# A change to a kernel

A Trainium2 kernel in raw Bass. Each change is traced through the code before it is run; then its result is given, and at the end why.

## The inputs

From the reference program:

~~~python
kernel_name = 'mk_seq_postln_d1_jaxref_r4_25c299'
_drawn_inputs = setup_inputs
def setup_inputs(seed: int=0):
    np.random.seed(seed)
    _w = jnp.asarray
    def _L0_attn_setup():
        import jax, jax.numpy as jnp
        import numpy as np
        EPS = 1.1920929e-07
        NUM_HEADS = 16
        SOFTCAP = 50.0
        def rms_norm(x):
            return x * jax.lax.rsqrt(jnp.mean(x * x, axis=-1, keepdims=True) + EPS)
        key = jax.random.key(seed)
        ks = jax.random.split(key, 5)
        B, S, D = (2, 512, 256)
        x = jax.random.normal(ks[0], (B, S, D), dtype=jnp.float32)
        w_q = jax.random.normal(ks[1], (D, D), dtype=jnp.float32) * 0.02
        w_k = jax.random.normal(ks[2], (D, D), dtype=jnp.float32) * 0.02
        w_v = jax.random.normal(ks[3], (D, D), dtype=jnp.float32) * 0.02
        w_o = jax.random.normal(ks[4], (D, D), dtype=jnp.float32) * 0.02
        return {'x': x, 'w_q': w_q, 'w_k': w_k, 'w_v': w_v, 'w_o': w_o}
    _L0_attn_in = _L0_attn_setup()
    def _L0_ffn_setup():
        import jax, jax.numpy as jnp
        import numpy as np
        EMB = 256
        FF = 4 * EMB
        def _ternary(w):
            scale = jnp.maximum(jnp.mean(jnp.abs(w)), 1e-08)
            w_t = jnp.clip(jnp.round(w / scale), -1.0, 1.0)
            return w + jax.lax.stop_gradient(w_t - w)
        key = jax.random.key(seed)
        kx, k1, k2, kb1, kb2 = jax.random.split(key, 5)
        x = jax.random.normal(kx, (4, 512, EMB), dtype=jnp.float32)
        lim1 = 1.0 / np.sqrt(EMB)
        lim2 = 1.0 / np.sqrt(FF)
        W1 = jax.random.uniform(k1, (FF, EMB), jnp.float32, -lim1, lim1)
        b1 = jax.random.uniform(kb1, (FF,), jnp.float32, -lim1, lim1)
        W2 = jax.random.uniform(k2, (EMB, FF), jnp.float32, -lim2, lim2)
        b2 = jax.random.uniform(kb2, (EMB,), jnp.float32, -lim2, lim2)
        return {'x': x, 'W1': W1, 'b1': b1, 'W2': W2, 'b2': b2}
    _L0_ffn_in = _L0_ffn_setup()
    _d = {'L0_attn_x': _L0_attn_in['x'], 'L0_attn_w_q': _L0_attn_in['w_q'], 'L0_attn_w_k': _L0_attn_in['w_k'], 'L0_attn_w_v': _L0_attn_in['w_v'], 'L0_attn_w_o': _L0_attn_in['w_o'], 'L0_ffn_W1': _L0_ffn_in['W1'], 'L0_ffn_b1': _L0_ffn_in['b1'], 'L0_ffn_W2': _L0_ffn_in['W2'], 'L0_ffn_b2': _L0_ffn_in['b2']}
    _x0 = _d['L0_attn_x']
    _d['L0_attn_x'] = jax.random.normal(jax.random.fold_in(jax.random.key(seed), 1), (4, 1024, 256), dtype=_x0.dtype)
    del _x0
    return _d
def setup_inputs(seed=0):
    import zlib
    import numpy as np
    out = dict(_drawn_inputs(seed))
    spreads = {}
    factors = {'L0_attn_w_q': 5.643,
     'L0_attn_w_k': 5.554,
     'L0_attn_w_v': 4.208,
     'L0_attn_w_o': 4.227,
     'L0_ffn_b1': 23.418,
     'L0_ffn_b2': 64.0}
    for name, (base, spread) in spreads.items():
        noise = np.random.default_rng([zlib.crc32(name.encode()), seed]).standard_normal(out[name].shape)
        drawn = base * np.exp(spread * noise) if base else spread * noise
        out[name] = jnp.asarray(drawn.astype(out[name].dtype))
    for name, factor in factors.items():
        out[name] = (out[name] * factor).astype(out[name].dtype)
    return out
~~~

## The kernel

This version passes the check below. Parts that the changes do not touch are left out, as marked.

~~~python
from contextlib import ExitStack
import concourse.bass as bass
from concourse import mybir
FP32, FP16, INT32 = mybir.dt.float32, mybir.dt.float16, mybir.dt.int32
ACT = mybir.ActivationFunctionType
ALU = mybir.AluOpType
AX = mybir.AxisListType
BATCH, SEQ, DIM = 4, 1024, 256
HEADS, HEAD_DIM, FF = 16, 16, 1024
SOFTCAP = 50.0
RMS_EPS, LN_EPS = 1.1920929e-07, 1e-05
P = 128
TILES = SEQ // P
CHUNK = 512
CT = CHUNK // P
GROUP_HEADS = 4
HGS = HEADS // GROUP_HEADS
UNITS = 2 * HGS
KT = DIM // P
FT = FF // P
GROUP = 1024
SIDE_BANKS = 3
def steps_of(half):
    steps = []
    for kt in range(CT * half):
        steps.append(([[(h, kt, (h % 2) * 512, 512, 0) for h in (2 * g, 2 * g + 1)] for g in range(2)], None))
    d = CT * half
    steps.append(([[(h, d, (h % 2) * 512, 512, 0) for h in (2 * g, 2 * g + 1)] for g in range(2)],
                  (2, 512, 1, 0)))
    steps.append(([[x for h in (2 * g, 2 * g + 1) for x in ((h, d + 1, (h % 2) * 512, 384, 128),
                                                           (h, d + 3, (h % 2) * 512 + 384, 128, 384))]
                   for g in range(2)], (2, 512, 2, 384)))
    steps.append(([[(h, d + 2, (h % 2) * 512 + (h // 2) * 256, 256, 256) for h in range(4)]], (4, 256, 1, 0)))
    return steps
STEPS = [steps_of(0), steps_of(1)]
UNIT_STEPS = [len(s) for s in STEPS]
UNIT_GROUPS = [sum(len(g) for g, _ in s) for s in STEPS]
UNIT_MASKS = [sum(len(g) for g, m in s if m) for s in STEPS]
def before_unit(per_half, u):
    return sum(per_half[v // HGS] if v < UNITS else 0 for v in range(u)) if u < UNITS else HGS * sum(per_half)
BATCH_STEPS, BATCH_GROUPS, BATCH_MASKS = (HGS * sum(x) for x in (UNIT_STEPS, UNIT_GROUPS, UNIT_MASKS))
SIDE_JOBS = ("w_qkv", "w_o", "b2", "h_scale", "t_mean", "w1", "w2",
             "fin", "prep_q", "prep_k", "xt", "qk", "v", "yt", "wo", "x1t", "f1", "f2")
def plan(kind):
    out = []
    if kind == "end":
        out += [("mask", UNITS - 1, UNIT_STEPS[1] - 1, -1), ("attend", UNITS - 1, UNIT_STEPS[1] - 1, -1),
                ("copy", UNITS - 1, -1), ("gelu", 0, -1), ("split", 0, 0, -1), ("fin", UNITS - 1, -1)]
        for t in range(CT + 2):
            if t < CT:
                out.append(("yt", 1, t, -1))
            if 0 < t <= CT:
                out.append(("wo", 1, t - 1, -1))
            if t < CT:
                out.append(("f2", 0, t, -1))
                if t + 1 < CT:
                    out.append(("split", 0, t + 1, -1))
            if t > 1:
                out += [("x1t", 1, t - 2, -1), ("f1", 1, t - 2, -1, 0), ("f1", 1, t - 2, -1, 1)]
        out.append(("gelu", 1, -1))
        for t in range(CT):
            out += [("split", 1, t, -1)]
            if t:
                out.append(("f2", 1, t - 1, -1))
        return out + [("f2", 1, CT - 1, -1)]
    for u in range(UNITS):
        half, hg = divmod(u, HGS)
        n = UNIT_STEPS[half]
        slots = {(s, w): [] for s in range(n) for w in (0, 1)}
        post1 = None if kind == "first" and half == 0 else (1 - half, hg, -1 if half == 0 else 0)
        post2 = None if kind == "first" else (half, hg, -1)
        if hg == 0 and post2:
            out.append(("gelu", half, -1))
        before = (u - 1, UNIT_STEPS[(u - 1) // HGS] - 1, 0) if u else (UNITS - 1, UNIT_STEPS[1] - 1, -1)
# ... lines 75 to 79 left out
        nxt = [] if kind == "last" and u == UNITS - 1 else [("prep_q", u + 1), ("prep_k", u + 1, 0)]
        if nxt and HGS <= u + 1 < UNITS:
            nxt.append(("prep_k", u + 1, 1))
        pair = None
# ... lines 84 to 86 left out
            pair = (2 + hg, 0)
        if half == 0:
            slots[0, 0] += nxt[:1]
            if post1:
                slots[1, 0].append(("yt", *post1))
                slots[1, 1].append(("wo", *post1))
            slots[1, 0] += nxt[1:]
            if post2:
                slots[0, 0].append(("split", *post2))
                slots[1, 0].append(("f2", *post2))
            if post1:
                slots[2, 0].append(("x1t", *post1))
                slots[2, 1] += [("f1", *post1, a) for a in (0, 1)]
            if pair:
                slots[0, 0] += [("xt", *pair, 0), ("xt", *pair, 1)]
                slots[1, 1] += [(k, *pair, t) for t in (0, 1) for k in ("qk", "v")] + [("norm", *pair)]
            if kind == "first":
                slots[2, 1] += [[("w_o",), ("b2",)],
                                [("h_sum",), ("h_scale",), ("t_sum", 0), ("t_mean", 0), ("t_sum", 1), ("t_mean", 1)],
                                [("t_make", 0), ("w1", 0), ("w1", 1)],
                                [("t_make", 1), ("w2", 0), ("w2", 1)]][hg]
        else:
            slots[1, 1].append(("yt", *post1))
            if post2:
                slots[1, 1].append(("split", *post2))
                slots[2, 1].append(("f2", *post2))
            slots[2, 1].append(("wo", *post1))
            if pair:
                slots[1, 0] += [("xt", *pair, 0), ("xt", *pair, 1)]
                slots[2, 0] += [("qk", *pair, 0), ("v", *pair, 0)]
                slots[3, 0] += [("qk", *pair, 1), ("v", *pair, 1), ("norm", *pair)]
            slots[4, 0] += [("x1t", *post1)] + nxt[:1]
            slots[4, 1] += [("f1", *post1, 0)]
            slots[5, 0] += nxt[1:]
            slots[5, 1] += [("f1", *post1, 1)]
        for s in range(n):
            out.append(("softmax", u, s))
            if s + 1 < n:
# ... lines 125 to 135 left out
PLANS = {k: plan(k) for k in ("first", "middle", "last", "end")}
PROLOGUE = ([("w_qkv", w) for w in range(3)]
            + [x for p in (0, 1) for x in (("xt", p, 0, 0), ("xt", p, 0, 1), ("qk", p, 0, 0), ("v", p, 0, 0),
                                           ("qk", p, 0, 1), ("v", p, 0, 1), ("norm", p, 0))]
            + [("prep_q", 0), ("prep_k", 0, 0), ("scores", 0, 0)])
LINKS = {"fin": 1, "norm": 14, "wo": 4, "f2": 2, "split": 1, "h_scale": 4, "t_mean": 1, "t_make": 1}
PAIRS = TILES // 2
def kind_of(b):
    return {0: "first", BATCH - 1: "last", BATCH: "end"}.get(b, "middle") if isinstance(b, int) else "middle"
def counted(events, weigh):
    return sum(weigh(e) for e in events)
class Count:
    def __init__(self, weigh):
        self.weigh = weigh
        self.prologue = counted(PROLOGUE, weigh)
        self.first = counted(PLANS["first"], weigh)
        self.middle = counted(PLANS["middle"], weigh)
        self.last = counted(PLANS["last"], weigh)
    def batch(self, b):
        if isinstance(b, int):
            done = [0, self.first]
            for _ in range(1, BATCH - 1):
                done.append(done[-1] + self.middle)
            done.append(done[-1] + self.last)
            return self.prologue + done[b]
        return b * self.middle + (self.prologue + self.first - self.middle)
    def before(self, b, i):
        return self.batch(b) + counted(PLANS[kind_of(b)][:i], self.weigh)
def of(*names):
    return lambda e: int(e[0] in names)
SIDE = Count(of(*SIDE_JOBS))
LINK = Count(lambda e: LINKS.get(e[0], 0))
PAIR = Count(of("norm"))
GELUS = Count(of("gelu"))
LN = Count(of("wo", "f2"))
OUTS = Count(of("f2"))
WOS = Count(of("wo"))
SPLITS = Count(of("split"))
SUMS = Count(of("h_sum", "t_sum", "t_make"))
COPIES = Count(of("copy"))
def build(nc, x, w_q, w_k, w_v, w_o, W1, b1, W2, b2, out):
# ... lines 177 to 179 left out
    with ctx:
        def sb(name, shape, dt=FP32):
            return ctx.enter_context(nc.sbuf_tensor(name, shape, dt))
        def sem(name):
            return ctx.enter_context(nc.semaphore(name))
# ... lines 185 to 190 left out
        b2_all = sb("b2_all", [P, DIM])
# ... lines 192 to 194 left out
        minus_half = sb("minus_half", [P, 1])
        tern = sb("tern", [P, 2, 4])
        h_scale = sb("h_scale", [P, 6])
# ... lines 198 to 201 left out
        ssq = sb("ssq", [P, 64])
        rms = sb("rms", [P, 2, 64])
        newton = sb("newton", [P, 64])
# ... lines 205 to 215 left out
        x_res = sb("x_res", [P, 2, DIM])
        z = sb("z", [P, 3, DIM])
        stats = sb("stats", [P, 6])
        mean_var = sb("mean_var", [P, 2])
        var_eps = sb("var_eps", [P, 1])
        inv_std = sb("inv_std", [P, 1])
        x1 = sb("x1", [P, 2, DIM])
        x1_parts = sb("x1_parts", [P, 2, 2, DIM], FP16)
        x1_b2 = sb("x1_b2", [P, CT, DIM])
# ... lines 225 to 227 left out
        y_out = sb("y_out", [P, 2, DIM])
# ... lines 229 to 238 left out
        scores = ctx.enter_context(nc.psum_tensor("scores", [P, 2, GROUP], FP32))
        attended = ctx.enter_context(nc.psum_tensor("attended", [P, CHUNK], FP32))
        side = [ctx.enter_context(nc.psum_tensor(f"side{i}", [P, 512], FP32)) for i in range(SIDE_BANKS)]
# ... lines 242 to 249 left out
        y_out_free = [sem("y_out_free0"), sem("y_out_free1")]
# ... lines 251 to 255 left out
        side_drained = sem("side_drained")
        linked = sem("linked")
# ... lines 258 to 266 left out
        var_ready = sem("var_ready")
        inv_std_ready = sem("inv_std_ready")
        x1_ready = sem("x1_ready")
        x1_b2_ready = sem("x1_b2_ready")
        gelu_done = sem("gelu_done")
        out_ready = sem("out_ready")
        held = [sem(f"held{n}") for n in range(3)]
        block = ctx.enter_context(nc.Block())
        def batches(eng, emit):
            for i, e in enumerate(PLANS["first"]):
                emit(0, i, e)
            with eng.Fori(1, BATCH - 1) as b:
                for i, e in enumerate(PLANS["middle"]):
                    emit(b, i, e)
            for i, e in enumerate(PLANS["last"]):
                emit(BATCH - 1, i, e)
            for i, e in enumerate(PLANS["end"]):
                emit(BATCH, i, e)
        def hold(eng, semaphore, value):
            eng.wait_ge(semaphore, value)
            if not isinstance(value, int):
                eng.sem_inc(held[eng is nc.vector and 0 or eng is nc.tensor and 1 or 2], 1)
        def tiles_at(b, first, n):
            return bass.ds(b * TILES + first, n)
        def kept_at(b, first, n):
            at = (b & 1) * TILES + first
            return slice(at, at + n) if isinstance(at, int) else bass.ds(at, n)
        def part_slots(b, t, which):
            tile = qk_parts[:, which, kept_at(b, t, 1)].rearrange("p a h c -> p (a h) c")
            if which == 0:
                slots = tile.rearrange("p h (r k d) -> p h r k d", r=2, k=2)
                return slots[:, :, :, 0, :], slots[:, :, :, 1, :]
            slots = tile.rearrange("p h (k r d) -> p h k r d", r=2, k=2)
            return slots[:, :, 0, :, :], slots[:, :, 1, :, :]
        def head_view(t, which):
            return qk_norm[:, t, which * DIM:(which + 1) * DIM].rearrange("p (h d) -> p h d", d=HEAD_DIM)\
                .unsqueeze(2).to_broadcast([P, HEADS, 2, HEAD_DIM])
        def group_index(b, u, s, g):
            half = min(u, UNITS - 1) // HGS if u < UNITS else 0
            in_unit = sum(len(x) for x, _ in STEPS[half][:s]) + g
            return b * BATCH_GROUPS + before_unit(UNIT_GROUPS, u) + in_unit
        def step_index(b, u, s):
            return b * BATCH_STEPS + before_unit(UNIT_STEPS, u) + s
        def step_parity(u, s):
            return (before_unit(UNIT_STEPS, u % UNITS) + s) % 2
# ... lines 312 to 324 left out
        def h_parts_of(b, t):
            return h_parts_odd if isinstance(b, int) and b == BATCH and t % 2 else h_parts
        def unit_half(u):
            return (u % UNITS) // HGS
        @block.sync
        def _(sp):
            def load_pair(b, pair):
                sp.dma_start(x_in[:, pair % 2], x_t[:, tiles_at(b, 2 * pair, 2), :]).then_inc(x_loaded[pair % 2], 16)
            def load_residual(b, half, t):
                sp.dma_start(x_res[:, t % 2], x_t[:, b * TILES + CT * half + t, :] if isinstance(b, int)
                             else x_t[:, bass.ds(b * TILES + CT * half + t, 1), :].rearrange("p a d -> p (a d)"))\
                    .then_inc(res_loaded[t % 2], 16)
# ... lines 337 to 343 left out
            def emit(b, i, e):
                if e[0] == "xt" and e[3] == 1:
                    pair, ahead = e[1], e[2]
                    if ahead == 0 or pair + 2 < PAIRS:
                        sp.wait_ge(side_drained, SIDE.before(b, i) + 1)
                        load_pair(b + 1, pair - 2 if ahead == 0 else pair + 2)
                if i == 0 and kind_of(b) == "middle":
                    sp.wait_ge(side_drained, SIDE.batch(b))
                    load_pair(b + 1, 0)
                    load_pair(b + 1, 1)
                if e[0] == "wo":
                    _, half, t, back = e
                    sp.wait_ge(side_drained, SIDE.before(b, i) + 1)
                    nb = b + back
                    if t + 2 < CT:
                        load_residual(nb, half, t + 2)
                    elif half == 0:
                        load_residual(nb, 1, t - 2)
                    elif not (isinstance(b, int) and b == BATCH):
                        load_residual(nb + 1, 0, t - 2)
                if e[0] == "f2":
                    _, half, t, back = e
                    sp.wait_ge(out_ready, OUTS.before(b, i) + 1)
                    nb = b + back
                    dst = out_t[:, bass.ds(nb * TILES + CT * half + t, 1), :].rearrange("p a d -> p (a d)") \
                        if not isinstance(nb, int) else out_t[:, nb * TILES + CT * half + t, :]
                    sp.dma_start(dst, y_out[:, t % 2]).then_inc(y_out_free[t % 2], 16)
            for par in range(2):
                sp.sem_inc(y_out_free[par], 16)
            batches(sp, emit)
            for par in range(2):
                sp.wait_ge(y_out_free[par], 16 + 16 * BATCH * TILES // 2)
        @block.gpsimd
        def _(pool):
            pool.memset(ident[:, :], 0.0).then_inc(consts_step, 1)
            pool.memset(ident16[:, :], 0.0).then_inc(consts_step, 1)
            pool.wait_ge(consts_step, 2)
            for m in (ident, ident16):
                pool.affine_select(out=m[:, :], in_=m[:, :], compare_op=ALU.not_equal, fill=1.0, base=0,
                                   pattern=[[-1, P]], channel_multiplier=1).then_inc(consts, 1)
            pool.memset(ones[:, :], 1.0).then_inc(consts, 1)
            pool.memset(minus_half[:, :], -0.5).then_inc(consts, 1)
            pool.memset(v_unit[:, :, :, :, HEAD_DIM:], 1.0).then_inc(consts, 1)
            pool.wait_ge(consts, 5)
            def low_parts(b, i, pair, ahead, wait):
                pool.wait_ge(high_ready, wait)
                for t in range(2):
                    for which in range(2):
                        high, low = part_slots(b + ahead, 2 * pair + t, which)
                        ins = pool.tensor_tensor(low, head_view(t, which), high, ALU.subtract)
                ins.then_inc(parts_ready, 1)
            def stage_values(b, u):
                n = TILES if unit_half(u) else CT
                hg = u % HGS
                bb = b + u // UNITS
                src = values[:, kept_at(bb, 0, n), GROUP_HEADS * HEAD_DIM * hg:GROUP_HEADS * HEAD_DIM * (hg + 1)]
                pool.tensor_copy(v_unit[:, u % 2, 0:n, :, 0:HEAD_DIM],
                                 src.rearrange("p t (h d) -> p t h d", d=HEAD_DIM)).then_inc(v_staged, 1)
            for p in (0, 1):
                low_parts(0, None, p, 0, p + 1)
            pool.wait_ge(side_drained, 3 + 12)
            stage_values(0, 0)
            def emit(b, i, e):
                if e[0] == "norm":
                    low_parts(b, i, e[1], e[2], PAIR.before(b, i) + 1)
                elif e[0] == "prep_q":
                    u = e[1]
                    pool.wait_ge(side_drained, SIDE.before(b, i))
                    if not (isinstance(b, int) and b == 0 and u < 2):
                        hold(pool, attend_done, step_index(b, u - 1, 0))
                    stage_values(b, u)
                elif e[0] in ("wo", "f2"):
                    pool.wait_ge(var_ready, LN.before(b, i) + 1)
                    pool.tensor_tensor(inv_std[:, :], var_eps[:, :], minus_half[:, :], ALU.pow)\
                        .then_inc(inv_std_ready, 1)
                    if e[0] == "wo":
                        _, half, t, _ = e
                        pool.wait_ge(x1_ready, WOS.before(b, i) + 1)
                        pool.tensor_tensor(x1_b2[:, t, :], x1[:, t % 2, :], b2_all[:, :], ALU.add)\
                            .then_inc(x1_b2_ready, 1)
                elif e[0] == "mask":
                    _, u, s, back = e
                    groups, diag = STEPS[unit_half(u)][s]
                    if diag:
                        n, stride, m, inner = diag
                        for g in range(len(groups)):
                            hold(pool, probs_ready, group_index(b + back, u, s, g) + 1)
                            buf = probs[:, step_parity(u, s), g, :]
                            for k in range(m):
                                view = buf.rearrange("p (h c) -> p h c", c=stride)[:, :, k * inner:k * inner + P]
                                ins = pool.affine_select(out=view, in_=view, compare_op=ALU.is_ge, fill=0.0,
                                                         base=0, pattern=[[0, n], [1, P]], channel_multiplier=-1)
                            ins.then_inc(masked, 1)
# ... lines 437 to 447 left out
            def emit(b, i, e):
                if e[0] == "softmax":
                    _, u, s = e
                    groups, _ = STEPS[unit_half(u)][s]
                    for g in range(len(groups)):
                        n = group_index(b, u, s, g)
                        prev = last_in_buffer(b, u, s, g)
                        if prev is not None:
                            act.wait_ge(probs_ready, prev)
                        act.wait_ge(scores_ready, n + 1)
                        act.activation(capped[:, g, :], scores[:, g, :], ACT.Tanh,
                                       scale=1.0 / (SOFTCAP * HEAD_DIM ** 0.5)).then_inc(capped_ready, 1)
                    if not (isinstance(b, int) and b == 0 and u == 0 and s < 2):
                        act.wait_ge(attend_done, step_index(b, u, s) - 1)
                    for g in range(len(groups)):
                        n = group_index(b, u, s, g)
                        act.wait_ge(capped_ready, n + 1)
                        act.activation(probs[:, step_parity(u, s), g, :], capped[:, g, :], ACT.Exp,
                                       scale=SOFTCAP).then_inc(probs_ready, 1)
                elif e[0] == "gelu":
                    half = e[1]
                    act.wait_ge(side_drained, SIDE.before(b, i))
                    for t in range(CT):
                        h = hidden[:, t].rearrange("p f t -> p (f t)")
                        ins = act.activation(h, h, ACT.Gelu)
                    ins.then_inc(gelu_done, 1)
            batches(act, emit)
        @block.tensor
        def _(pe):
# ... lines 477 to 512 left out
            def side_bank(b, local, in_prologue, own_wait):
                base = 0 if in_prologue else SIDE.batch(b)
                (hold if own_wait else lambda e, *x: e.wait_ge(*x))(pe, side_drained, base + max(local - SIDE_BANKS + 1, 0))
                return side[local % SIDE_BANKS]
            def emit(b, i, e, events=None, local=None):
# ... lines 518 to 537 left out
                elif kind in ("h_scale", "t_mean", "w1", "w2"):
                    pe.wait_ge(summed, SUMS.before(b, i))
                elif kind in ("prep_q", "prep_k"):
                    u = e[1]
# ... lines 542 to 544 left out
                elif kind == "xt":
                    pair, ahead = e[1], e[2]
                    pe.wait_ge(x_loaded[pair % 2], ((b + ahead) * (PAIRS // 2) + pair // 2 + 1) * 16)
                elif kind in ("qk", "v", "wo", "f1", "x1t"):
                    if kind == "x1t":
                        pe.wait_ge(x1_ready, done(b, i, ("wo", *e[1:]), WOS))
                    elif kind in ("qk", "v"):
                        pass
                bank = side_bank(b, local, events is not None, kind in ("prep_q", "prep_k"))
# ... lines 554 to 630 left out
                ins.then_inc(side_filled, 1)
            def done(b, i, event, count=SIDE):
                k = PLANS[kind_of(b)].index(event)
                assert k < i
                return count.before(b, k + 1)
            def last_before(b, i, name):
                events = PLANS[kind_of(b)]
                return SIDE.before(b, max(k for k in range(i) if events[k][0] == name) + 1)
            def prep_done(b, i, u):
                events = PLANS[kind_of(b)]
                return SIDE.before(b, max(k for k in range(i) if events[k][0] in ("prep_q", "prep_k")) + 1)
            def xt_done(b, i, e, events):
                if events is not None:
                    return counted(events[:max(k for k in range(i) if events[k][0] == "xt") + 1], SIDE.weigh)
                return last_before(b, i, "xt")
# ... lines 646 to 654 left out
        def _(dve):
            links = [0]
            def link(ins, wait=dve.wait_ge):
                links[0] += 1
                ins.then_inc(linked, 1)
                wait(linked, link_base[0] + links[0])
            link_base = [0]
            def normalise(b, pair, ahead):
                flat = qk_raw[:, :, :].rearrange("p t c -> p (t c)")
                n = PAIRS * (b + ahead) + pair
                if not (isinstance(n, int) and n == 0):
                    dve.wait_ge(parts_ready, n)
                link(dve.tensor_tensor(qk_norm[:, :, :].rearrange("p t c -> p (t c)"), flat, flat, ALU.mult))
                link(dve.tensor_reduce(ssq[:, :], qk_norm[:, :, :].rearrange("p t (h d) -> p (t h) d", d=HEAD_DIM),
                                       AX.X, ALU.add))
                link(dve.tensor_scalar(ssq[:, :], ssq[:, :], 1.0 / HEAD_DIM, RMS_EPS, ALU.mult, ALU.add))
                link(dve.tensor_scalar(rms[:, 0, :].bitcast(INT32), ssq[:, :].bitcast(INT32), -0.5, float(0x5F3759DF),
                                       ALU.mult, ALU.add))
                for k in range(3):
                    y, y2 = rms[:, k % 2, :], rms[:, (k + 1) % 2, :]
                    link(dve.tensor_tensor(newton[:, :], y, y, ALU.mult))
                    link(dve.scalar_tensor_tensor(newton[:, :], newton[:, :], -0.5, ssq[:, :], op0=ALU.mult,
                                                  op1=ALU.mult))
                    link(dve.scalar_tensor_tensor(y2, newton[:, :], 1.5, y, op0=ALU.add, op1=ALU.mult))
                link(dve.tensor_tensor(qk_norm[:, :, :].rearrange("p t (h d) -> p (t h) d", d=HEAD_DIM),
                                       qk_raw[:, :, :].rearrange("p t (h d) -> p (t h) d", d=HEAD_DIM),
                                       rms[:, 1, :].unsqueeze(2).to_broadcast([P, 64, HEAD_DIM]), ALU.mult))
                for t in range(2):
                    for which in range(2):
                        high, _ = part_slots(b + ahead, 2 * pair + t, which)
                        ins = dve.tensor_copy(high, head_view(t, which))
                ins.then_inc(high_ready, 1)
            def layernorm(b, i, src, dst):
                link(dve.bn_stats(stats[:, :], src), wait=lambda *x: hold(dve, *x))
                link(dve.bn_aggr(mean_var[:, :], stats[:, :]))
                dve.tensor_scalar(var_eps[:, :], mean_var[:, 1:2], LN_EPS, None, ALU.add).then_inc(var_ready, 1)
                dve.wait_ge(inv_std_ready, LN.before(b, i) + 1)
                return dve.tensor_scalar(dst, src, mean_var[:, 0:1], inv_std[:, 0:1], ALU.subtract, ALU.mult)
            def emit(b, i, e, n=None, local=None, base=None):
                kind = e[0]
                if base is None:
                    base = LINK.before(b, i)
                link_base[0], links[0] = base, 0
                if kind == "norm":
                    normalise(b, e[1], e[2])
                    assert links[0] == LINKS["norm"], links[0]
                elif kind == "copy":
                    u = e[1]
                    dve.wait_ge(attend_done, step_index(b + e[2], u, 0) + UNIT_STEPS[unit_half(u)])
                    dve.tensor_copy(yT_unit[:, :], attended[:, :]).then_inc(yT_copied, 1)
                elif kind == "split":
                    _, half, t, back = e
                    dve.wait_ge(gelu_done, GELUS.before(b, i))
                    dve.wait_ge(side_filled, SIDE.before(b, i))
                    h = hidden[:, t].rearrange("p f c -> p (f c)")
                    parts = h_parts_of(b, t)
                    link(dve.tensor_scalar(parts[:, 0, :], h, h_scale[:, 4:5], None, ALU.mult))
                    dve.scalar_tensor_tensor(parts[:, 1, :], h, h_scale[:, 4:5], parts[:, 0, :],
                                             op0=ALU.mult, op1=ALU.subtract).then_inc(h_split, 1)
                elif kind == "h_sum":
                    dve.wait_ge(b1_loaded, 16)
                    dve.tensor_reduce(h_scale[:, 0:1], b1_col[:, :], AX.X, ALU.max,
                                      apply_absolute_value=True).then_inc(summed, 1)
                elif kind == "t_sum":
                    dve.wait_ge((w1_loaded, w2_loaded)[e[1]], 16)
                    dve.tensor_reduce(tern[:, e[1], 0:1], (w1_in, w2_in)[e[1]].rearrange("p a c -> p (a c)"),
                                      AX.X, ALU.add, apply_absolute_value=True).then_inc(summed, 1)
                elif kind == "t_make":
                    w = e[1]
                    dve.wait_ge(side_drained, SIDE.before(b, i))
                    dve.wait_ge(parts_ready, PAIRS)
                    flat = (w1_in, w2_in)[w].rearrange("p a c -> p (a c)")
                    dst = (w1_tern, w2_tern)[w].rearrange("p a c -> p (a c)")
                    link(dve.tensor_scalar(w_neg, flat, tern[:, w, 3:4], None, ALU.is_lt))
                    dve.scalar_tensor_tensor(dst, flat, tern[:, w, 2:3], w_neg, op0=ALU.is_gt,
                                             op1=ALU.subtract).then_inc(summed, 1)
                if kind not in SIDE_JOBS:
                    return
# ... lines 733 to 791 left out
                elif kind == "wo":
                    _, half, t, back = e
                    bb = b + back
                    dve.wait_ge(res_loaded[t % 2], (bb * (TILES // 2) + (CT * half + t) // 2 + 1) * 16)
                    dve.tensor_tensor(z[:, 0, :], bank[:, 0:DIM], x_res[:, t % 2, :], ALU.add)\
                        .then_inc(side_drained, 1)
                    dve.wait_ge(side_drained, n + 1)
                    w = WOS.before(b, i)
                    if not (isinstance(w, int) and w == 0):
                        dve.wait_ge(x1_b2_ready, w)
                    link(layernorm(b, i, z[:, 0, :], x1[:, t % 2, :]))
                    link(dve.tensor_copy(x1_parts[:, t % 2, 0, :], x1[:, t % 2, :]))
                    dve.tensor_tensor(x1_parts[:, t % 2, 1, :], x1[:, t % 2, :], x1_parts[:, t % 2, 0, :],
                                      ALU.subtract)\
                        .then_inc(x1_ready, 1)
                elif kind == "x1t":
                    dve.tensor_copy(x1T[:, e[2] % 2].rearrange("p a k c -> p (a k c)"), bank16[:, 0:2 * DIM])\
                        .then_inc(side_drained, 1)
# ... lines 810 to 815 left out
                elif kind == "f2":
                    _, half, t, back = e
                    dve.scalar_tensor_tensor(z[:, 1 + t % 2, :], bank[:, 0:DIM], h_scale[:, 5:6],
                                             x1_b2[:, t, :], op0=ALU.mult, op1=ALU.add)\
                        .then_inc(side_drained, 1)
                    dve.wait_ge(side_drained, n + 1)
                    dve.wait_ge(y_out_free[t % 2], stored_before(b, i, t) + 16)
                    layernorm(b, i, z[:, 1 + t % 2, :], y_out[:, t % 2, :]).then_inc(out_ready, 1)
                assert links[0] == LINKS.get(kind, 0), (kind, links[0])
            def stored_before(b, i, t):
                c = Count(lambda e: 16 * int(e[0] == "f2" and e[2] % 2 == t % 2))
                return c.before(b, i)
            base = 0
            for i, e in enumerate(PROLOGUE):
# ... lines 830 to 833 left out
def parts_needed(half):
    return PAIRS if half else PAIRS // 2
def emit_prologue(pe, e, i, local, emit):
    if e[0] != "norm":
        emit(0, i, e, events=PROLOGUE, local=local)
_INS = ["L0_attn_x", "L0_attn_w_q", "L0_attn_w_k", "L0_attn_w_v", "L0_attn_w_o",
        "L0_ffn_W1", "L0_ffn_b1", "L0_ffn_W2", "L0_ffn_b2"]
def kernel(**inputs):
# ... lines 842 to 846 left out
    for name in _INS:
        a = np.ascontiguousarray(inputs[name])
        arrays[f"in_{name}"] = a
        args.append(nc.dram_tensor(f"in_{name}", a.shape, mybir.dt.from_np(a.dtype), kind="ExternalInput").ap())
    args.append(nc.dram_tensor("out", (BATCH, SEQ, DIM), FP32, kind="ExternalOutput").ap())
# ... lines 852 to 855 left out
~~~

## The check

Each version is built for the chip and then run in the instruction-level simulator with its race detector on. The run must end, and the outputs must be finite and agree with the reference within bounds. A version can fail by a data race, a semaphore race, a deadlock, NaN or inf, wrong values, a read of memory that it has not written, or a refusal by the build. The simulator fills memory that was never written with NaN and refuses most reads of bytes that still belong to an earlier tile.

## Change 1, to the kernel above

~~~diff
--- before.py
+++ after.py
@@ -51,18 +51,22 @@
                 out.append(("yt", 1, t, -1))
             if 0 < t <= CT:
                 out.append(("wo", 1, t - 1, -1))
+                out.append(("ln1", 1, t - 1, -1))
             if t < CT:
                 out.append(("f2", 0, t, -1))
                 if t + 1 < CT:
                     out.append(("split", 0, t + 1, -1))
+                out.append(("ln2", 0, t, -1))
+            if 0 < t <= CT:
+                out.append(("add_b2", 1, t - 1, -1))
             if t > 1:
                 out += [("x1t", 1, t - 2, -1), ("f1", 1, t - 2, -1, 0), ("f1", 1, t - 2, -1, 1)]
         out.append(("gelu", 1, -1))
         for t in range(CT):
-            out += [("split", 1, t, -1)]
+            out += [("split", 1, t, -1), ("f2", 1, t, -1)]
             if t:
-                out.append(("f2", 1, t - 1, -1))
-        return out + [("f2", 1, CT - 1, -1)]
+                out.append(("ln2", 1, t - 1, -1))
+        return out + [("ln2", 1, CT - 1, -1)]
     for u in range(UNITS):
         half, hg = divmod(u, HGS)
         n = UNIT_STEPS[half]
@@ -87,38 +91,57 @@
             pair = (2 + hg, 0)
         if half == 0:
             slots[0, 0] += nxt[:1]
+            if pair:
+                slots[0, 0] += [("xt", *pair, 0), ("xt", *pair, 1)]
+                slots[0, 1] += [("qk", *pair, 0), ("v", *pair, 0)]
             if post1:
                 slots[1, 0].append(("yt", *post1))
-                slots[1, 1].append(("wo", *post1))
+            if post2:
+                slots[1, 0].append(("split", *post2))
             slots[1, 0] += nxt[1:]
+            if post1:
+                slots[1, 1] += [("wo", *post1)]
+                slots[2, 0].append(("ln1", *post1))
+            if pair:
+                slots[1, 1] += [("qk", *pair, 1), ("v", *pair, 1), ("norm0", *pair), ("norm1", *pair),
+                                ("norm2", *pair), ("low", *pair)]
+            if nxt:
+                slots[1, 1].append(("stage", u + 1))
             if post2:
-                slots[0, 0].append(("split", *post2))
-                slots[1, 0].append(("f2", *post2))
+                slots[2, 0].append(("f2", *post2))
             if post1:
                 slots[2, 0].append(("x1t", *post1))
-                slots[2, 1] += [("f1", *post1, a) for a in (0, 1)]
-            if pair:
-                slots[0, 0] += [("xt", *pair, 0), ("xt", *pair, 1)]
-                slots[1, 1] += [(k, *pair, t) for t in (0, 1) for k in ("qk", "v")] + [("norm", *pair)]
+                slots[2, 1] += [("f1", *post1, 0), ("add_b2", *post1), ("f1", *post1, 1)]
+            if post2:
+                slots[2, 1] += [("ln2", *post2)]
             if kind == "first":
                 slots[2, 1] += [[("w_o",), ("b2",)],
                                 [("h_sum",), ("h_scale",), ("t_sum", 0), ("t_mean", 0), ("t_sum", 1), ("t_mean", 1)],
                                 [("t_make", 0), ("w1", 0), ("w1", 1)],
                                 [("t_make", 1), ("w2", 0), ("w2", 1)]][hg]
         else:
-            slots[1, 1].append(("yt", *post1))
+            if pair:
+                slots[0, 0] += [("xt", *pair, 0), ("xt", *pair, 1)]
+                slots[0, 1] += [("qk", *pair, 0), ("v", *pair, 0)]
+                slots[1, 0] += [("qk", *pair, 1), ("v", *pair, 1)]
+                slots[1, 1] += [("norm0", *pair)]
+                slots[2, 0] += [("norm1", *pair)]
+                slots[3, 0] += [("norm2", *pair), ("low", *pair)]
+            slots[2, 0].insert(0, ("yt", *post1))
+            slots[3, 0].append(("wo", *post1))
             if post2:
-                slots[1, 1].append(("split", *post2))
-                slots[2, 1].append(("f2", *post2))
-            slots[2, 1].append(("wo", *post1))
-            if pair:
-                slots[1, 0] += [("xt", *pair, 0), ("xt", *pair, 1)]
-                slots[2, 0] += [("qk", *pair, 0), ("v", *pair, 0)]
-                slots[3, 0] += [("qk", *pair, 1), ("v", *pair, 1), ("norm", *pair)]
-            slots[4, 0] += [("x1t", *post1)] + nxt[:1]
-            slots[4, 1] += [("f1", *post1, 0)]
+                slots[2, 1].append(("split", *post2))
+                slots[3, 1].append(("f2", *post2))
+            slots[3, 1].append(("ln1", *post1))
+            if post2:
+                slots[4, 0].append(("ln2", *post2))
+            slots[4, 0] += nxt[:1]
+            slots[4, 1] += [("add_b2", *post1), ("x1t", *post1)]
             slots[5, 0] += nxt[1:]
-            slots[5, 1] += [("f1", *post1, 1)]
+            slots[5, 1] += [("f1", *post1, 0)]
+            slots[6, 0] += [("f1", *post1, 1)]
+            if nxt:
+                slots[1, 1].append(("stage", u + 1))
         for s in range(n):
             out.append(("softmax", u, s))
             if s + 1 < n:
@@ -136,9 +159,10 @@
 PLANS = {k: plan(k) for k in ("first", "middle", "last", "end")}
 PROLOGUE = ([("w_qkv", w) for w in range(3)]
             + [x for p in (0, 1) for x in (("xt", p, 0, 0), ("xt", p, 0, 1), ("qk", p, 0, 0), ("v", p, 0, 0),
-                                           ("qk", p, 0, 1), ("v", p, 0, 1), ("norm", p, 0))]
+                                           ("qk", p, 0, 1), ("v", p, 0, 1), ("norm0", p, 0), ("norm1", p, 0),
+                                           ("norm2", p, 0), ("low", p, 0))]
             + [("prep_q", 0), ("prep_k", 0, 0), ("scores", 0, 0)])
-LINKS = {"fin": 1, "norm": 14, "wo": 4, "f2": 2, "split": 1, "h_scale": 4, "t_mean": 1, "t_make": 1}
+LINKS = {"fin": 1, "norm0": 2, "norm1": 8, "norm2": 4, "wo": 2, "ln1": 2, "f2": 2, "split": 1, "h_scale": 4, "t_mean": 1, "t_make": 1}
 PAIRS = TILES // 2
 def kind_of(b):
     return {0: "first", BATCH - 1: "last", BATCH: "end"}.get(b, "middle") if isinstance(b, int) else "middle"
@@ -165,11 +189,12 @@
     return lambda e: int(e[0] in names)
 SIDE = Count(of(*SIDE_JOBS))
 LINK = Count(lambda e: LINKS.get(e[0], 0))
-PAIR = Count(of("norm"))
+PAIR = Count(of("low"))
 GELUS = Count(of("gelu"))
 LN = Count(of("wo", "f2"))
-OUTS = Count(of("f2"))
-WOS = Count(of("wo"))
+OUTS = Count(of("ln2"))
+LN1S = Count(of("ln1"))
+ADDS = Count(of("add_b2"))
 SPLITS = Count(of("split"))
 SUMS = Count(of("h_sum", "t_sum", "t_make"))
 COPIES = Count(of("copy"))
@@ -216,9 +241,9 @@
         x_res = sb("x_res", [P, 2, DIM])
         z = sb("z", [P, 3, DIM])
         stats = sb("stats", [P, 6])
-        mean_var = sb("mean_var", [P, 2])
-        var_eps = sb("var_eps", [P, 1])
-        inv_std = sb("inv_std", [P, 1])
+        mean_var = sb("mean_var", [P, 2, 2])
+        var_eps = sb("var_eps", [P, 2])
+        inv_std = sb("inv_std", [P, 2])
         x1 = sb("x1", [P, 2, DIM])
         x1_parts = sb("x1_parts", [P, 2, 2, DIM], FP16)
         x1_b2 = sb("x1_b2", [P, CT, DIM])
@@ -361,7 +386,7 @@
                         load_residual(nb, 1, t - 2)
                     elif not (isinstance(b, int) and b == BATCH):
                         load_residual(nb + 1, 0, t - 2)
-                if e[0] == "f2":
+                if e[0] == "ln2":
                     _, half, t, back = e
                     sp.wait_ge(out_ready, OUTS.before(b, i) + 1)
                     nb = b + back
@@ -404,9 +429,9 @@
             pool.wait_ge(side_drained, 3 + 12)
             stage_values(0, 0)
             def emit(b, i, e):
-                if e[0] == "norm":
+                if e[0] == "low":
                     low_parts(b, i, e[1], e[2], PAIR.before(b, i) + 1)
-                elif e[0] == "prep_q":
+                elif e[0] == "stage":
                     u = e[1]
                     pool.wait_ge(side_drained, SIDE.before(b, i))
                     if not (isinstance(b, int) and b == 0 and u < 2):
@@ -414,13 +439,15 @@
                     stage_values(b, u)
                 elif e[0] in ("wo", "f2"):
                     pool.wait_ge(var_ready, LN.before(b, i) + 1)
-                    pool.tensor_tensor(inv_std[:, :], var_eps[:, :], minus_half[:, :], ALU.pow)\
+                    k = int(e[0] == "f2")
+                    pool.tensor_tensor(inv_std[:, k:k + 1], var_eps[:, k:k + 1], minus_half[:, :], ALU.pow)\
                         .then_inc(inv_std_ready, 1)
-                    if e[0] == "wo":
-                        _, half, t, _ = e
-                        pool.wait_ge(x1_ready, WOS.before(b, i) + 1)
-                        pool.tensor_tensor(x1_b2[:, t, :], x1[:, t % 2, :], b2_all[:, :], ALU.add)\
-                            .then_inc(x1_b2_ready, 1)
+                elif e[0] == "add_b2":
+                    t = e[2]
+                    pool.wait_ge(x1_ready, LN1S.before(b, i))
+                    pool.wait_ge(side_drained, SIDE.before(b, i))
+                    pool.tensor_tensor(x1_b2[:, t, :], x1[:, t % 2, :], b2_all[:, :], ALU.add)\
+                        .then_inc(x1_b2_ready, 1)
                 elif e[0] == "mask":
                     _, u, s, back = e
                     groups, diag = STEPS[unit_half(u)][s]
@@ -547,7 +574,7 @@
                     pe.wait_ge(x_loaded[pair % 2], ((b + ahead) * (PAIRS // 2) + pair // 2 + 1) * 16)
                 elif kind in ("qk", "v", "wo", "f1", "x1t"):
                     if kind == "x1t":
-                        pe.wait_ge(x1_ready, done(b, i, ("wo", *e[1:]), WOS))
+                        pe.wait_ge(x1_ready, done(b, i, ("ln1", *e[1:]), LN1S))
                     elif kind in ("qk", "v"):
                         pass
                 bank = side_bank(b, local, events is not None, kind in ("prep_q", "prep_k"))
@@ -659,7 +686,7 @@
                 ins.then_inc(linked, 1)
                 wait(linked, link_base[0] + links[0])
             link_base = [0]
-            def normalise(b, pair, ahead):
+            def squares(b, pair, ahead):
                 flat = qk_raw[:, :, :].rearrange("p t c -> p (t c)")
                 n = PAIRS * (b + ahead) + pair
                 if not (isinstance(n, int) and n == 0):
@@ -667,15 +694,20 @@
                 link(dve.tensor_tensor(qk_norm[:, :, :].rearrange("p t c -> p (t c)"), flat, flat, ALU.mult))
                 link(dve.tensor_reduce(ssq[:, :], qk_norm[:, :, :].rearrange("p t (h d) -> p (t h) d", d=HEAD_DIM),
                                        AX.X, ALU.add))
+            def inverse_rms():
                 link(dve.tensor_scalar(ssq[:, :], ssq[:, :], 1.0 / HEAD_DIM, RMS_EPS, ALU.mult, ALU.add))
                 link(dve.tensor_scalar(rms[:, 0, :].bitcast(INT32), ssq[:, :].bitcast(INT32), -0.5, float(0x5F3759DF),
                                        ALU.mult, ALU.add))
-                for k in range(3):
-                    y, y2 = rms[:, k % 2, :], rms[:, (k + 1) % 2, :]
-                    link(dve.tensor_tensor(newton[:, :], y, y, ALU.mult))
-                    link(dve.scalar_tensor_tensor(newton[:, :], newton[:, :], -0.5, ssq[:, :], op0=ALU.mult,
-                                                  op1=ALU.mult))
-                    link(dve.scalar_tensor_tensor(y2, newton[:, :], 1.5, y, op0=ALU.add, op1=ALU.mult))
+                for k in range(2):
+                    newton_step(k)
+            def newton_step(k):
+                y, y2 = rms[:, k % 2, :], rms[:, (k + 1) % 2, :]
+                link(dve.tensor_tensor(newton[:, :], y, y, ALU.mult))
+                link(dve.scalar_tensor_tensor(newton[:, :], newton[:, :], -0.5, ssq[:, :], op0=ALU.mult,
+                                              op1=ALU.mult))
+                link(dve.scalar_tensor_tensor(y2, newton[:, :], 1.5, y, op0=ALU.add, op1=ALU.mult))
+            def normalise(b, pair, ahead):
+                newton_step(2)
                 link(dve.tensor_tensor(qk_norm[:, :, :].rearrange("p t (h d) -> p (t h) d", d=HEAD_DIM),
                                        qk_raw[:, :, :].rearrange("p t (h d) -> p (t h) d", d=HEAD_DIM),
                                        rms[:, 1, :].unsqueeze(2).to_broadcast([P, 64, HEAD_DIM]), ALU.mult))
@@ -684,20 +716,39 @@
                         high, _ = part_slots(b + ahead, 2 * pair + t, which)
                         ins = dve.tensor_copy(high, head_view(t, which))
                 ins.then_inc(high_ready, 1)
-            def layernorm(b, i, src, dst):
+            def statistics(k, src):
                 link(dve.bn_stats(stats[:, :], src), wait=lambda *x: hold(dve, *x))
-                link(dve.bn_aggr(mean_var[:, :], stats[:, :]))
-                dve.tensor_scalar(var_eps[:, :], mean_var[:, 1:2], LN_EPS, None, ALU.add).then_inc(var_ready, 1)
-                dve.wait_ge(inv_std_ready, LN.before(b, i) + 1)
-                return dve.tensor_scalar(dst, src, mean_var[:, 0:1], inv_std[:, 0:1], ALU.subtract, ALU.mult)
+                link(dve.bn_aggr(mean_var[:, k, :], stats[:, :]))
+                dve.tensor_scalar(var_eps[:, k:k + 1], mean_var[:, k, 1:2], LN_EPS, None, ALU.add)\
+                    .then_inc(var_ready, 1)
+            def layernorm(k, src, dst):
+                return dve.tensor_scalar(dst, src, mean_var[:, k, 0:1], inv_std[:, k:k + 1], ALU.subtract, ALU.mult)
             def emit(b, i, e, n=None, local=None, base=None):
                 kind = e[0]
                 if base is None:
                     base = LINK.before(b, i)
                 link_base[0], links[0] = base, 0
-                if kind == "norm":
+                if kind == "norm0":
+                    squares(b, e[1], e[2])
+                elif kind == "norm1":
+                    inverse_rms()
+                elif kind == "norm2":
                     normalise(b, e[1], e[2])
-                    assert links[0] == LINKS["norm"], links[0]
+                elif kind == "ln1":
+                    _, half, t, back = e
+                    dve.wait_ge(inv_std_ready, last_ln(b, i, "wo"))
+                    w = ADDS.before(b, i)
+                    if not (isinstance(w, int) and w == 0):
+                        dve.wait_ge(x1_b2_ready, w)
+                    link(layernorm(0, z[:, 0, :], x1[:, t % 2, :]))
+                    link(dve.tensor_copy(x1_parts[:, t % 2, 0, :], x1[:, t % 2, :]))
+                    dve.tensor_tensor(x1_parts[:, t % 2, 1, :], x1[:, t % 2, :], x1_parts[:, t % 2, 0, :],
+                                      ALU.subtract).then_inc(x1_ready, 1)
+                elif kind == "ln2":
+                    t = e[2]
+                    dve.wait_ge(inv_std_ready, last_ln(b, i, "f2"))
+                    dve.wait_ge(y_out_free[t % 2], stored_before(b, i, t) + 16)
+                    layernorm(1, z[:, 1 + t % 2, :], y_out[:, t % 2, :]).then_inc(out_ready, 1)
                 elif kind == "copy":
                     u = e[1]
                     dve.wait_ge(attend_done, step_index(b + e[2], u, 0) + UNIT_STEPS[unit_half(u)])
@@ -796,14 +847,7 @@
                     dve.tensor_tensor(z[:, 0, :], bank[:, 0:DIM], x_res[:, t % 2, :], ALU.add)\
                         .then_inc(side_drained, 1)
                     dve.wait_ge(side_drained, n + 1)
-                    w = WOS.before(b, i)
-                    if not (isinstance(w, int) and w == 0):
-                        dve.wait_ge(x1_b2_ready, w)
-                    link(layernorm(b, i, z[:, 0, :], x1[:, t % 2, :]))
-                    link(dve.tensor_copy(x1_parts[:, t % 2, 0, :], x1[:, t % 2, :]))
-                    dve.tensor_tensor(x1_parts[:, t % 2, 1, :], x1[:, t % 2, :], x1_parts[:, t % 2, 0, :],
-                                      ALU.subtract)\
-                        .then_inc(x1_ready, 1)
+                    statistics(0, z[:, 0, :])
                 elif kind == "x1t":
                     dve.tensor_copy(x1T[:, e[2] % 2].rearrange("p a k c -> p (a k c)"), bank16[:, 0:2 * DIM])\
                         .then_inc(side_drained, 1)
@@ -819,11 +863,13 @@
                                              x1_b2[:, t, :], op0=ALU.mult, op1=ALU.add)\
                         .then_inc(side_drained, 1)
                     dve.wait_ge(side_drained, n + 1)
-                    dve.wait_ge(y_out_free[t % 2], stored_before(b, i, t) + 16)
-                    layernorm(b, i, z[:, 1 + t % 2, :], y_out[:, t % 2, :]).then_inc(out_ready, 1)
+                    statistics(1, z[:, 1 + t % 2, :])
                 assert links[0] == LINKS.get(kind, 0), (kind, links[0])
+            def last_ln(b, i, name):
+                events = PLANS[kind_of(b)]
+                return LN.before(b, max(k for k in range(i) if events[k][0] == name) + 1)
             def stored_before(b, i, t):
-                c = Count(lambda e: 16 * int(e[0] == "f2" and e[2] % 2 == t % 2))
+                c = Count(lambda e: 16 * int(e[0] == "ln2" and e[2] % 2 == t % 2))
                 return c.before(b, i)
             base = 0
             for i, e in enumerate(PROLOGUE):
~~~

### Trace

1. Diff in order.
 - End plan: `wo` gains `ln1`, `f2` gains `ln2`, and `add_b2` appears. The last loop becomes `split t`, `f2 t`, then `ln2 t-1`.
 - Unit slots: `xt`/`qk`/`v`/`norm*`/`low`, `yt`, `wo`, `split`, `f2`, `f1` and `x1t` are re-placed, and `stage`, `ln1`, `ln2` and `add_b2` are added.
 - PROLOGUE and `LINKS`: `norm` splits into `norm0/1/2`, and `wo` into `wo` plus `ln1`.
 - Counts: PAIR counts `low`, OUTS counts `ln2`, and LN1S and ADDS are new.
 - Buffers: `mean_var` [P,2,2], `var_eps` [P,2], `inv_std` [P,2], with column 0 for `wo` and column 1 for `f2`.
 - Sync: the store moves to `ln2`.
 - GpSimd: staging moves to `stage`, the pow takes column k, and the b2 addition moves to `add_b2`.
 - PE: the `x1t` wait is on LN1S.
 - Vector: `normalise` and `layernorm` are split. `last_ln` is new.

2. Link counts. `squares` makes 2 links. `inverse_rms` makes 2 plus 2 Newton steps of 3, which is 8. `normalise` makes 3 + 1 = 4. The sum is 14, as before. `wo` makes 2 in `statistics`, `ln1` makes 2, and `f2` makes 2. The assertion at the end of the side jobs, `links[0] == LINKS.get(kind, 0)`, holds for `wo` and `f2`. The Newton parity also holds: k = 2 reads `rms[:,0]` and writes `rms[:,1]`, which is what the product reads.

3. Is anything called `norm` still needed? `emit_prologue` skips only `"norm"`, so PE `emit` now receives `norm0`, `norm1`, `norm2` and `low` in the prologue. The dispatch at its start is left out. In the batches PE's emit already received `norm`, so non-side kinds have some path there, but the exact prologue handling is not printed. No finding rests on it.

4. Does `stage` keep its order? `stage(u+1)` waits for `SIDE.before` and for `attend_done` at `step_index(b, u-1, 0)` of its own u. With unit 5 current, it waits for all attends before unit 5, which does not depend on unit 6. In half 1 it sits in slot (1,1), after the second `v` in (1,0), so the values copied are drained. PE's consumer of `v_staged` is left out. The printed part gives no cycle.

5. `x1` and `x1_b2`. `ln1` waits `x1_b2_ready` to reach `ADDS.before`, so every earlier reader of `x1` has finished. `add_b2` waits `x1_ready` for all `ln1` so far and `side_drained` for all side jobs so far. In half 0, `f2(0,hg)` is at (2,0) and `add_b2(1,hg)` at (2,1), so the old tile's reader has drained. In half 1 the slots are (3,1) and (4,1). In the end plan at t = 1, `f2(0,1)` precedes `add_b2(1,0)`. The overwrites are closed by `pool.wait_ge(side_drained, SIDE.before(b, i))`.

6. Reads of `x1_b2` in the end plan. `ln1(1,1)` waits for the addition of tile 0, and `ln1(1,3)` for that of tile 2. Tile 3 is read by `f2(1,3)`. Before it, `ln2(1,0)` and `ln2(1,1)` wait on later GpSimd pows. The Trainium skill's "GPSIMD Engine Reference" warns that consecutive Pool instructions are no barrier between Q7 cores, though each core works on its share in order. The completion of a later Pool instruction across all eight cores comes after each core's earlier share, so this read is covered.

7. `x1_parts` and `z`. `ln1(1,2)` in the end plan overwrites slot 0, whose reader `x1t(1,0)` is emitted in the preceding trip (t = 2) and must drain on Vector first. `z[:,1+t%2]` alternates, so `f2(1,1)` writes slot 2 while `ln2(1,0)` still needs slot 1. That is separate storage.

8. Now the statistics, which have one column for all `f2`. In a middle unit of half 0, `f2` is at (2,0) and `ln2` at (2,1). In half 1 they are at (3,1) and (4,0). In the end plan's first loop the order is `f2(0,t)`, `split(0,t+1)`, `ln2(0,t)`. Each `ln2` comes before the next `f2`, so column 1 holds the right tile. The wait on `inv_std_ready` inside `ln2` also orders GpSimd's read of `var_eps` before the next write.

9. The end plan's last loop, by hand:
 - t = 0: `split(1,0)`, `f2(1,0)`.
 - t = 1: `split(1,1)`, `f2(1,1)`, `ln2(1,0)`.
 - t = 2: `split(1,2)`, `f2(1,2)`, `ln2(1,1)`.
 - t = 3: `split(1,3)`, `f2(1,3)`, `ln2(1,2)`; then `ln2(1,3)`.

 Here two `f2` run before the first `ln2`. `f2(1,0)` ends by writing `var_eps[:,1:2]` and raising `var_ready`. GpSimd then runs `pool.tensor_tensor(inv_std[:, k:k + 1], var_eps[:, k:k + 1], ...)` with k = 1. Next Vector runs `f2(1,1)`, whose `statistics(1, ...)` writes `var_eps[:,1:2]` again.

10. Does any wait order that second write after GpSimd's read? Vector's waits between the two are these. `split(1,1)` waits `gelu_done` (Scalar), `side_filled` (PE) and one `linked`. The bank of `f2(1,1)` is filled by PE, which depends on `h_split` and on Vector's drains. `f2` then waits `side_drained` at n+1 and two `linked` values, all raised by Vector. None is raised by GpSimd after the pow of `f2(1,0)`. The old `layernorm` had `dve.wait_ge(inv_std_ready, LN.before(b, i) + 1)` inside every `f2`; that wait now lives in `ln2(1,0)`, which is after the second write. So the read by GpSimd and the write by Vector are unordered: a write-after-read race across engines on `var_eps` column 1. It repeats with `f2(1,2)`: `ln2(1,0)` waits for the pow of `f2(1,1)`, so this pair is ordered, and the same holds for the later pairs. The open pair is the first one.

11. There is a value fault beside it. `f2(1,1)` also overwrites `mean_var[:,1,:]` before `ln2(1,0)` reads it. `last_ln(b, i, "f2")` resolves to `f2(1,1)`, so `inv_std` column 1 is then tile 1's as well. `ln2(1,0)` normalises `z[:,1]` of tile 0 with tile 1's mean and deviation, and tiles 1 and 2 get those of tiles 2 and 3. Only tile 3 of the last half is right. The row deviations differ by some percent, so finite wrong outputs result on every timing.

12. Ranking. Both faults lie in the last loop of the end plan. The unordered `var_eps` pair arises at `f2(1,1)`, before `ln2(1,0)` produces the first wrong tile, and no semaphore path closes it whatever the timing. A race detector working from ordering should report it during the run, before the outputs are compared. If the detector reported no race, the comparison would be expected to fail with wrong values. The forecast is a data race.

Verdict before the run: it fails with a data race (chance of passing: 3 in 100).

### Result

The version failed with a data race.

~~~text
RaceCondition: Single-core race (core 0)
WRITE(var_eps) without proper synchronization with prior op READ(var_eps) which is Pool instruction #425, but this WRITE is only synchronized with Pool instructions through #423.
Prior Instruction I-1419 :  PL TensorTensor wait:S[var_ready]>=61 out=[dt.float32@inv_std_set+1:[[2, 128], [1, 1]]] in=[dt.float32@var_eps_set+1:[[2, 128], [1, 1]], dt.float32@minus_half_set:[[1, 128], [1, 1]]] op=AluOpType.pow  update:S[inv_std_ready]++1
Current Instruction I-11090 : DVE TensorScalarPtr wait:S[linked]>=482 out=[dt.float32@var_eps_set+1:[[2, 128], [1, 1]]] in=[dt.float32@mean_var_set+3:[[4, 128], [1, 1]], 0.00001] op0=AluOpType.add reverse0=False op1=AluOpType.bypass reverse1=False apply_transpose=False is_tensor_scalar_addr=False is_scalar_tensor_tensor=False is_tensor_tensor_scan=False negate_second_output=False  update:S[var_ready]++1
~~~

## Trying a fix

Step 10 found this fault. `var_ready`>=61 marks Pool #425, the pow of `f2(1,0)`, whose read of `var_eps` column 1 races I-11090, the write in `f2(1,1)`, ordered only through #423. Putting `ln2(1,t-1)` before `f2(1,t)` supplies the wait and also cures step 11.

~~~diff
--- before.py
+++ after.py
@@ -64,7 +64,8 @@
         out.append(("gelu", 1, -1))
         for t in range(CT):
-            out += [("split", 1, t, -1), ("f2", 1, t, -1)]
+            out += [("split", 1, t, -1)]
             if t:
                 out.append(("ln2", 1, t - 1, -1))
+            out.append(("f2", 1, t, -1))
         return out + [("ln2", 1, CT - 1, -1)]
     for u in range(UNITS):
~~~

Each `ln2` now waits for the pow of its own `f2`, then reads its statistics before the next `f2` replaces them. `split(1,t)` still stands between `f2(1,t-1)` and its `ln2`. Event totals, links and buffer sizes stay equal. Before `f2(1,3)`, the wait in `ln2(1,0)` also covers the earlier `add_b2(1,3)`. The residual risk is a second fault in the unexecuted tail or in the left-out `h_parts` handshake. Chance of passing: 90 in 100.

The patched version passed the check.

The pass confirms that the reordered tail is ordered and gives right values; the patched version was not run on a chip. The patch cures both the race and the value fault of step 11. It gives up only issuing `f2(1,t)` ahead of `ln2(1,t-1)`; `split(1,t)` still stands between `f2(1,t-1)` and its `ln2`. The other printed schedules already place each `ln2` before the next `f2`, so they need no mending.

## Why change 1 failed

The deciding rule is that another engine's read must be ordered before the overwrite by a semaphore wait, direct or through a chain of waits. It comes from the message and from the Trainium skill, "Trainium Architecture — The Big Picture", which says that engines run in parallel and synchronise only through semaphores. Before the change, `layernorm` waited for `inv_std_ready` inside each `f2`. A chip would be harmed too: by the code, `ln2(1,0)` uses the next tile's statistics on any timing (not run).

The trace in hindsight. The verdict and the forecast of a data race were right. Steps 9 and 10 decided it. Their finding on the first pair holds, but the words "It repeats with `f2(1,2)`" in step 10 are false: as the rest of that sentence says, that pair is ordered.

Steps 3 and 4 left PE's handling of `norm0` and of `v_staged` open because those lines are left out. The patched version keeps these parts, and it passed. Step 10's account of PE's dependence on `h_split` also rested on left-out lines; the message confirms that no path ordered the pair. Step 11's second fault is absent from the patched version; its "some percent" was a guess and was not tested by a run.

To carry over. When a fused step is split into a producing and a consuming event with a wait moved to the consumer, list every loop and tail of the schedule. Check that no second producer into the same single buffer is emitted before the first consumer.
